# A change to a kernel

A Trainium2 kernel in raw Bass. Each change is traced through the code before it is run; then its result is given, and at the end why.

## The inputs

The reference program's inputs, by name, type and shape:

~~~text
L0_attn_u: float32 [4, 1024, 256]
L0_attn_log_neg_real: float32 [64]
L0_attn_imag: float32 [64]
L0_attn_B_mat: float32 [64, 256]
L0_attn_C_mat: float32 [256, 64]
L0_attn_D: float32 [256]
L0_attn_gamma: float32 [256]
L0_attn_beta: float32 [256]
L0_ffn_gate_w: float32 [64, 256]
L0_ffn_gate_bias: float32 [64]
L0_ffn_eg_w: float32 [64, 128, 256]
L0_ffn_eu_w: float32 [64, 128, 256]
L0_ffn_ed_w: float32 [64, 256, 128]
L0_ffn_sg_w: float32 [256, 256]
L0_ffn_su_w: float32 [256, 256]
L0_ffn_sd_w: float32 [256, 256]
L1_attn_Wq: float32 [256, 1024]
L1_attn_bq: float32 [1024]
L1_attn_Wk: float32 [256, 1024]
L1_attn_bk: float32 [1024]
L1_attn_Wv: float32 [256, 1024]
L1_attn_bv: float32 [1024]
L1_attn_Wo: float32 [1024, 256]
L1_attn_bo: float32 [256]
L1_ffn_w_gate: int32 [768, 256]
L1_ffn_w_up: int32 [768, 256]
L1_ffn_w_down: int32 [256, 768]
~~~

## The kernel

This version passes the check below. Parts that the changes do not touch are left out, as marked.

~~~python
import math
from contextlib import ExitStack
import concourse.bass as bass
from concourse import mybir
ALU = mybir.AluOpType
ACT = mybir.ActivationFunctionType
AX = mybir.AxisListType
F32 = mybir.dt.float32
BF16 = mybir.dt.bfloat16
I32 = mybir.dt.int32
P = 128
BATCH, SEQ, D = 4, 1024, 256
T = BATCH * SEQ
NT = T // P
DC = D // P
NS = 64
E, GROUPS, TOPG, TOPK = 64, 8, 4, 6
# ... lines 18 to 23 left out
STREAM = 32
FILLS, ZERO_ROW = 16, 4 * ROW
H, C = 16, 64
# ... lines 27 to 35 left out
def view(ap, dims, offset=0):
    return bass.AP(tensor=ap.tensor, offset=ap.offset + offset, ap=[list(ap.ap[0])] + [list(d) for d in dims])
def wait(eng, sem, value):
    if isinstance(value, int) and value <= 0:
        return
    eng.wait_ge(sem, value)
def settle(eng, sem):
    eng.sem_inc(sem, 1)
class Chain:
    def __init__(self, eng, sem):
        self.eng, self.sem, self.n = eng, sem, 0
# ... lines 47 to 57 left out
    def sb(self, name, shape, dt=F32):
        return self.ctx.enter_context(self.nc.sbuf_tensor(f"{self.tag}_{name}", shape, dt))
    def ps(self, name, shape=(P, 512), dt=F32):
        return self.ctx.enter_context(self.nc.psum_tensor(f"{self.tag}_{name}", list(shape), dt))
    def sem(self, name):
        return self.ctx.enter_context(self.nc.semaphore(f"{self.tag}_{name}"))
def tokens(ap):
    return ap.rearrange("(n p) d -> p n d", p=P)
def make_constants(nc, a, k):
    k.ident = a.sb("ident", [P, P])
    k.before = a.sb("before", [P, P])
# ... lines 69 to 106 left out
def normalise_and_route(nc, k, io, scratch):
    with ExitStack() as ctx:
# ... lines 109 to 114 left out
        sel, key, top8 = a.sb("sel", [P, E, NT]), k.key, k.top8
# ... lines 116 to 127 left out
        turned, evacuated, logit_done, score_done, zeroed = (
            a.sem(s) for s in ("turned", "evac", "logit", "score", "zeroed"))
# ... lines 130 to 138 left out
        with nc.Block(no_gpsimd_drain=True) as block:
# ... lines 140 to 198 left out
            def _(pe):
# ... lines 200 to 207 left out
                for n in range(NT + 2):
                    if n < NT:
                        pe.wait_ge(xn_done, n + 1)
                        wait(pe, evacuated, n - 3)
                        for c in range(DC):
                            ins = nc.tensor.transpose(turn[n % 4][:, c, :], k.xn[:, n, c * P:(c + 1) * P], k.ident[:])
# ... lines 214 to 329 left out
def fetch_weights(k, io, sp, i, j):
    at = i + j * STREAM
    rows = io["experts"].rearrange("(e p) d -> p e d", p=P)
    fetch = sp.value_load(k.fetch[0:1, at:at + 1], min_val=0, max_val=2 * E - 1)
    sp.dma_start(k.w[j][:].unsqueeze(1), rows[:, bass.ds(fetch // 2, 1), :], cond=fetch % 2).then_inc(k.w_in[j], 16)
def recurrence_and_shared(nc, k, io, scratch):
    with ExitStack() as ctx:
# ... lines 337 to 360 left out
        HALF = SEQ // 512
        pair = lambda x, p: x[:, 2 * p:2 * p + 2, :].rearrange("p n d -> p (n d)")
        with nc.Block(no_gpsimd_drain=True) as block:
# ... lines 364 to 496 left out
            def _(pe):
                pe.wait_ge(w_in, W_ALL)
                def states_in(b):
                    for h in range(HALF):
                        n = b * HALF + h
                        wait(pe, z_free, n - 1)
                        for c in range(DC):
                            ins = nc.tensor.matmul(z[h][:], bT[:, c, :], k.xnT[:, 4 * n:4 * n + 4, c, :],
                                                   start=(c == 0), stop=(c == DC - 1))
                        ins.then_inc(z_done, 1)
                def outputs(b):
                    pe.wait_ge(hs_done, b + 1)
                    pe.wait_ge(diag_done, DC)
                    for p in range(4 * b, 4 * b + 4):
                        wait(pe, u_done, p - 1)
                        for i in range(2):
# ... lines 513 to 515 left out
                            for h in range(DC):
                                ins = nc.tensor.matmul(y[p % 2][:, i * D + h * P:i * D + (h + 1) * P], k.xnT[:, n, h, :],
                                                       diag[:, h, :], start=False, stop=(h == DC - 1),
                                                       skip_group_check=True)
                        ins.then_inc(y_done, 1)
                def up(q):
                    for i in range(NSH):
                        n = q * NSH + i
                        wait(pe, sh_done, n)
                        for dst, w in ((ups, suT), (gps, sgT)):
                            for c in range(DC):
                                ins = nc.tensor.matmul(dst[:], w[:, c, i * P:(i + 1) * P],
# ... lines 528 to 530 left out
                def down(q):
                    pe.wait_ge(sh_done, NSH * (q + 1))
                    for p in range(2 * q, 2 * q + 2):
                        wait(pe, sy_free, p - 1)
                        for u in range(2):
# ... lines 536 to 539 left out
                            ins = nc.tensor.matmul(out, k.ones[0:1, :], beta[0:1, :], start=False, stop=True,
                                                   skip_group_check=True)
# ... lines 542 to 556 left out
def routed_experts(nc, k, io, scratch):
    RING, HALF_RING = SLOT_BLOCKS // STREAM, SLOT_BLOCKS // STREAM // 2
    TURNS = STREAM
    with ExitStack() as ctx:
# ... lines 561 to 563 left out
        xT = [a.sb(f"xT{j}", [P, DC, P]) for j in range(RING)]
# ... lines 565 to 569 left out
        row = [a.sb(f"row{u}", [P, RING], I32) for u in range(2)]
# ... lines 571 to 575 left out
        turned, xT_ready, gu_done, gate_ready, hid_ready, y_done, y_ready = (
            a.sem(s) for s in ("turned", "xT", "gu", "gate", "hid", "y_done", "y_ready"))
# ... lines 578 to 582 left out
        x_in, y_out = ([a.sem(f"{s}{j}") for j in range(RING)] for s in ("x_in", "y_out"))
# ... lines 584 to 589 left out
        with nc.Block(no_gpsimd_drain=True) as block:
# ... lines 591 to 611 left out
            def _(pe):
                def turn(j, i):
                    pe.wait_ge(x_in[j], i * 16 + 16)
                    wait(pe, xT_ready, done(i, j) - 2)
                    for c in range(DC):
                        ins = nc.tensor.transpose(tr[j % 2][:, c, :], xr[:, j, c * P:(c + 1) * P], k.ident[:])
                    ins.then_inc(turned, 1)
                def up(j, i):
# ... lines 620 to 622 left out
                    for s in range(2):
                        for c in range(DC):
                            ins = nc.tensor.matmul(gu[j % 2][:, s, :], w[j][:, (2 * s + c) * P:(2 * s + c + 1) * P],
# ... lines 626 to 669 left out
            def _(dve):
# ... lines 671 to 727 left out
                def turn(i, u):
                    for j in range(RING):
                        dve.wait_ge(turned, done(i, j))
                        wait(dve, gu_done, done(i, j) - RING)
                        nc.vector.tensor_copy(xT[j][:], tr[j % 2][:]).then_inc(xT_ready, 1)
# ... lines 733 to 758 left out
            def _(sp):
                x_rows = scratch["slot_x"].rearrange("(b p) d -> p b d", p=P)
                def load_x(i, j):
                    wait(sp, turned, done(i, j) - RING)
# ... lines 763 to 792 left out
def combine(nc, k, io, scratch):
    with ExitStack() as ctx:
        a = Alloc(nc, ctx, "cmb")
        RING, TURN_RING, GROUP, LATE, DIAG = 5, 4, 4, 2, 5
# ... lines 797 to 801 left out
        xT = a.sb("xT", [P, TURN_RING, DC, P])
# ... lines 803 to 806 left out
        first_done, diag_ready, acc_done, summed, moments, pow_done, xn_done, turned, evacuated = (
            a.sem(s) for s in ("first", "diag", "acc", "summed", "moments", "pow", "xn", "turned", "evac"))
        x2_done, x2_out, bo_in, w_in, dequant = (a.sem(s) for s in ("x2", "x2_out", "bo_in", "w_in", "dequant"))
# ... lines 810 to 813 left out
        with nc.Block(no_gpsimd_drain=True) as block:
            @block.gpsimd
            def _(pool):
                c = Chain(pool, pool_step)
                for g in range(NT // GROUP):
                    pool.wait_ge(moments, (g + 1) * GROUP)
# ... lines 820 to 823 left out
            def _(dve):
# ... lines 825 to 861 left out
                def normalise(g):
                    dve.wait_ge(pow_done, g + 1)
                    for n in range(g * GROUP, (g + 1) * GROUP):
                        v.tensor_scalar(k.xn[:, n, 0:D], k.x[:, n, :], mv[:, n, 0:1], rstd[:, n:n + 1],
                                        ALU.subtract, ALU.mult).then_inc(xn_done, 1)
                    dve.wait_ge(xn_done, (g + 1) * GROUP)
                    dve.wait_ge(bo_in, 16)
                    v.tensor_tensor(k.x[:, members(g), :], k.x[:, members(g), :],
                                    view(bo[:], [[0, GROUP], [1, D]]), ALU.add).then_inc(x2_done, 1)
# ... lines 871 to 890 left out
            def _(pe):
                for n in range(NT + AFTER):
                    if n < NT:
# ... lines 894 to 896 left out
                        for j in range(DIAG):
                            ins = nc.tensor.matmul(acc[n % 2][:, 0:D], diag[n % 4][:, j, :], y[n % RING][:, j, :],
                                                   start=(j == 0), stop=(j == DIAG - 1))
                        ins.then_inc(acc_done, 1)
                    if n >= AFTER:
# ... lines 902 to 904 left out
                        for c in range(DC):
                            ins = nc.tensor.transpose(tr[i % 2][:, c, :], k.xn[:, i, c * P:(c + 1) * P], k.ident[:])
                        ins.then_inc(turned, 1)
            @block.scalar
            def _(act):
                def weigh(n):
                    wait(act, acc_done, n - 3)
                    for j in range(DIAG):
                        ins = nc.scalar.activation(diag[n % 4][:, j, :], k.ident[:], ACT.Copy,
                                                   scale=k.choice_w[:, j, n:n + 1])
                    ins.then_inc(diag_ready, 1)
                weigh(0)
                weigh(1)
                for n in range(NT + AFTER):
                    if n + 2 < NT:
                        weigh(n + 2)
                    if n >= AFTER:
                        i = n - AFTER
                        act.wait_ge(turned, i + 1)
                        wait(act, xT_out[i % TURN_RING], 16 * (i // TURN_RING))
                        nc.scalar.copy(xT[:, i % TURN_RING], tr[i % 2][:]).then_inc(evacuated, 1)
# ... lines 926 to 929 left out
            def _(sp):
# ... lines 931 to 934 left out
                def store(g):
                    sp.wait_ge(x2_done, g + 1)
                    sp.dma_start(tokens(scratch["x2"])[:, members(g), :], k.x[:, members(g), :]).then_inc(x2_out, 16)
                for n in range(RING):
                    load(n)
                sp.dma_start(bo[:], io["bo"].partition_broadcast(P)).then_inc(bo_in, 16)
# ... lines 941 to 943 left out
                def load_stage(i):
                    name, c = (("wgT", DC), ("wuT", DC), ("wdT", HT))[i]
                    sp.dma_start(stage[i][:].rearrange("p (c n) -> p c n", c=c),
                                 io[name].rearrange("(c p) n -> p c n", p=P)).then_inc(stage_in, 16)
                BIAS, STAGE, WO = {5: 0, 6: 1, 7: 2}, {9: 0, 11: 1, 13: 2}, 16
                for n in range(RING, NT):
# ... lines 950 to 954 left out
                    if n == WO:
                        sp.dma_start(k.wo[:], io["Wo"].rearrange("(c p) n -> p c n", p=P)).then_inc(w_in, 16)
                    if n % GROUP == 0 and n >= 3 * GROUP:
                        store(n // GROUP - 3)
                for g in range(NT // GROUP - 3, NT // GROUP):
                    store(g)
                sp.wait_ge(evacuated, NT)
                sp.dma_start(scratch["xT"][NT], xT[:, TURN_RING - 1].rearrange("p c t -> p (c t)")
                             ).then_inc(xT_out[TURN_RING - 1], 16)
                sp.wait_ge(x2_out, 16 * NT // GROUP)
# ... lines 965 to 967 left out
                    sp.wait_ge(xT_out[j], 16 * (NT // TURN_RING + (j == TURN_RING - 1)))
RANGE = C // 2
# ... lines 970 to 987 stand in the diff
EXP_AND_LN = "natural_log_exp_and_others"
def attention_and_ffn(nc, k, io, scratch):
    with ExitStack() as ctx:
        a = Alloc(nc, ctx, "at")
        wqkv, bias, part_rows, wo, wgT, wuT, wdT = k.wqkv, k.bias, k.part_rows, k.wo, k.wgT, k.wuT, k.wdT
# ... lines 993 to 1002 stand in the diff
        log_den, inv = (a.sb(s, [P, NB * P]) for s in ("log_den", "inv"))
        inv2 = log_den
# ... lines 1005 to 1016 stand in the diff
        kp_ready, vp_ready, mult_done, sub_done, exp_done, pv_done = (
            a.sem(s) for s in ("kp", "vp", "mult", "sub", "exp", "pv"))
        num_done, den_done, log_done, inv_ready, newton = (
            a.sem(s) for s in ("num_done", "den_done", "log_done", "inv_ready", "newton"))
        silu_done, hid_done, acc_done, y_ready, settled, zeroed = (
            a.sem(s) for s in ("silu", "hid", "acc", "y_ready", "settled", "zeroed"))
# ... lines 1023 to 1027 left out
                    tile(i * BODY + (FIRST + j), j % 2)
        def first(t):
            return isinstance(t, int) and t == 0
# ... lines 1031 to 1060 stand in the diff
            return nc.vector.tensor_tensor(out, other, keys, ALU.mult)
        with nc.Block() as block:
            @block.sync
            def _(sp):
                def load(t, u):
                    if not isinstance(t, int) or t >= 2:
                        sp.wait_ge(work_done, work_use(t - 2, "U2"))
                        settle(sp, settled)
# ... lines 1069 to 1081 stand in the diff
                    if not first(t):
                        finish(t - 1)
                load(0, 0)
                tile_loop(sp, tile)
                finish(NT - 1)
                sp.wait_ge(y_out, 16 * NT)
            @block.gpsimd
# ... lines 1089 to 1096 stand in the diff
                        nc.gpsimd.tensor_tensor(rows(m[h], FRONT), turned(k_top), rows(m[h], FRONT), ALU.mult).then_inc(max_step, 1)
                    elif step == 1:
# ... lines 1099 to 1111 stand in the diff
                            pool.wait_ge(max_step, t * 6 + (3 + 3 * unit_of(c)))
                        pool.wait_ge(mult_done, count(t, c))
                        nc.gpsimd.tensor_tensor(part(s_slot, c), part(s_slot, c), by_query(m[unit_of(c)][:], c),
                                                ALU.subtract).then_inc(sub_done, 1)
                        if c in MAXIMA_HERE:
                            maxima(t, 1, MAXIMA_HERE[c])
                        if c in MAXIMA_NEXT:
# ... lines 1119 to 1124 stand in the diff
                for t in pv_slot + s_slot:
# ... lines 1126 to 1131 stand in the diff
            def _(act):
# ... lines 1133 to 1152 stand in the diff
                    nc.scalar.copy(vv[:], source[:]).then_inc(v_out, 1)
                def keep_up(t, r, use):
                    act.wait_ge(work_done, use)
                    wait(act, hid_done, t)
# ... lines 1157 to 1167 stand in the diff
                    act.wait_ge(den_done, count(t, NCH - 1 if h else NTRI - 1))
                    wait(act, newton, n * 3)
                    nc.scalar.activation(log_den[:], den[h][:], ACT.Ln).then_inc(log_done, 1)
                    act.wait_ge(log_done, n + 1)
                    nc.scalar.activation(inv[:], log_den[:], ACT.Exp, scale=-1.0).then_inc(inv_ready, 1)
                def silu(t):
                    act.wait_ge(up_out, t * NUP + NUP)
                    wait(act, acc_done, t)
# ... lines 1176 to 1184 stand in the diff
                        act.wait_ge(sub_done, count(t, c))
                        nc.scalar.activation(part(s_slot, c), part(s_slot, c), ACT.Exp, scale=C ** -0.5
                                             ).then_inc(exp_done, 1)
# ... lines 1188 to 1194 stand in the diff
                            reciprocal(t, 0)
                        if c == KEEP_V1:
                            keep_v(t * 2 + 1, work_use(t, "V1"))
                        if c in KEEP_UP:
                            r = KEEP_UP[c]
                            keep_up(t, r, work_use(t, f"U{r}"))
                        if c == SILU:
                            silu(t)
                        if c in KEEP_K:
# ... lines 1204 to 1209 stand in the diff
                            show_k(t, u, 1)
                        if c == SHOW_K_NEXT:
                            show_k(t + 1, 1 - u, 0)
                nc.scalar.preload_act_table_set(EXP_AND_LN)
                keep_k(0, 0, 0)
# ... lines 1215 to 1220 stand in the diff
            @block.vector
            def _(dve):
                v = nc.vector
# ... lines 1224 to 1240 stand in the diff
                    if step == 0:
                        dve.wait_ge(work_done, use)
                        wait(dve, max_step, t * 6)
                        v.tensor_tensor_scan(k_top[:, cols], flat(keep_max), source[:], 0.0, ALU.add, ALU.max
                                             ).then_inc(scanned, 1)
                    else:
                        v.tensor_tensor_scan(k_low[:, cols], flat(keep_min), source[:], 0.0, ALU.add, ALU.min
                                             ).then_inc(scanned, 1)
                def divide(t, h, step):
                    n = t * 2 + h
                    if step == 0:
                        dve.wait_ge(inv_ready, n + 1)
                        v.tensor_tensor(den[h][:], den[h][:], inv[:], ALU.mult).then_inc(newton, 1)
                    elif step == 1:
                        dve.wait_ge(newton, n * 3 + 1)
                        v.scalar_tensor_tensor(out=inv2[:], in0=den[h][:], scalar=2.0, in1=inv[:],
                                               op0=ALU.subtract, op1=ALU.mult).then_inc(newton, 1)
                    else:
                        dve.wait_ge(newton, n * 3 + 2)
                        dve.wait_ge(num_done, count(t, NCH - 1 if h else NTRI - 1))
                        wait(dve, acc_done, t)
                        v.scalar_tensor_tensor(out=attnT[:, NB * h:NB * h + NB, :].rearrange("p c t -> p (c t)"),
                                               in0=num[h][:], scalar=-1.0, in1=inv2[:], op0=ALU.mult, op1=ALU.mult
                                               ).then_inc(newton, 1)
# ... lines 1265 to 1274 stand in the diff
                    for c in range(NCH):
                        if not AHEAD < c <= BACK:
                            products(t, c)
                        if AHEAD <= c < BACK:
                            products(t, c + 1)
                        if c >= LAG:
# ... lines 1281 to 1286 stand in the diff
                        if c in DIVIDE_PAST and not first(t):
                            divide(t - 1, 1, DIVIDE_PAST[c])
                        if c in DIVIDE_HERE:
                            divide(t, 0, DIVIDE_HERE[c])
                        if c == OUTPUT and not first(t):
                            output(t - 1)
                for half in range(2):
                    for step in range(2):
                        scan(0, half, step, half + 1, source=(work, first_k)[half])
                dve.wait_ge(padded, 4)
                tile_loop(dve, tile)
                for c in range(NCH - LAG, NCH):
                    times_v(NT - 1, c)
                for step in range(3):
                    divide(NT - 1, 1, step)
# ... lines 1302 to 1313 stand in the diff
                        for h in range(2):
                            tile = 2 * r + h
                            for c in range(DC):
                                ins = nc.tensor.matmul(work[:, (2 * s + h) * P:(2 * s + h + 1) * P],
                                                       w[:, c, tile * P:(tile + 1) * P], xT[u][:, c, :],
# ... lines 1319 to 1334 stand in the diff
                        wait(pe, newton, t * 6 + (3 * h - 4))
                    pe.wait_ge(exp_done, count(t, c))
                    sum_rows(den[h], s_slot, c).then_inc(den_done, 1)
                def sum_num(t, c):
                    h = unit_of(c)
                    if c in (0, NTRI):
                        wait(pe, newton, t * 6 + (3 * h - 3))
                    pe.wait_ge(pv_done, count(t, c))
                    sum_rows(num[h], pv_slot, c).then_inc(num_done, 1)
                def down(t, step):
                    if step == 0:
                        pe.wait_ge(hid_done, t + 1)
                        wait(pe, y_ready, t)
                    if step < 3:
                        for i in (2 * step, 2 * step + 1):
                            nc.tensor.matmul(misc[:, 0:D], hid[:, i // 2, i % 2, :], wdT[:, i, :], start=(i == 0),
# ... lines 1351 to 1354 left out
                    for i in (2 * step - 6, 2 * step - 5):
                        ins = nc.tensor.matmul(misc[:, 0:D], attnT[:, i, :], wo[:, i, :], start=False,
# ... lines 1357 to 1363 stand in the diff
                        up(u, 0)
                    elif c == 4:
                        pe.wait_ge(up_out, t * NUP + 1)
                        project(t + 1, 1 - u, 1, 0)
                    elif c == 8:
                        pe.wait_ge(k_out, t * 2 + 3)
                        project(t + 1, 1 - u, 1, 1)
# ... lines 1371 to 1391 stand in the diff
                        prepare(t, u, c)
                        if c:
# ... lines 1394 to 1399 stand in the diff
                            down(t, DOWN_HERE[c])
                project(0, 0, 1, 0)
                project(0, 0, 1, 1, into=first_k)
# ... lines 1403 to 1416 stand in the diff
def lay_out_shared(k, a):
    first = {"xnT": (NT, D), "bT": (DC, P), "cT": (D,), "sgT": (DC, NSH * P), "suT": (DC, NSH * P), "sdT": (NSH, D),
             "beta": (D,), "zeros": (ZERO_ROW,), "bu": (2, SEQ), "gamma": (D,)}
    last = {"wq": (DC, HC), "wk": (DC, HC), "wv": (DC, HC), "wo": (HC // P, D), "wgT": (DC, HID), "wuT": (DC, HID),
            "wdT": (HT, D), "keep_max": (H // 2, C), "keep_min": (H // 2, C)}
    sizes = lambda table: sum(math.prod(shape) for shape in table.values())
    region = a.sb("region", [P, max(sizes(first), sizes(last))])
    def carve(table):
        parts, at = [], 0
        for shape in table.values():
            part = region[:, at:at + math.prod(shape)]
# ... lines 1428 to 1433 left out
    k.wqkv = [wq, wk, wv]
    k.bias, k.part_rows = a.sb("bias", [P, 3, HC], BF16), a.sb("part_rows", [P, P], BF16)
# ... lines 1436 to 1444 left out
            k.slot = b.sb("slot", [P, NT, 8], I32)
# ... lines 1446 to 1461 left out
def kernel(**inputs):
# ... lines 1463 to 1488 left out
    io = {n: nc.dram_tensor(n, v.shape, mybir.dt.from_np(v.dtype), kind="ExternalInput").ap()
          for n, v in arrays.items()}
    io["out"] = nc.dram_tensor("out", (T, D), F32, kind="ExternalOutput").ap()
# ... lines 1492 to 1497 left out
~~~

## The check

Each version is built for the chip and then run in the instruction-level simulator with its race detector on. The run must end, and the outputs must be finite and agree with the reference within bounds. A version can fail by a data race, a semaphore race, a deadlock, NaN or inf, wrong values, a read of memory that it has not written, or a refusal by the build. The simulator fills memory that was never written with NaN and refuses most reads of bytes that still belong to an earlier tile. The race detector takes semaphore waits and drains, with what follows from them, as order. Queue order serves between TensorE's matmuls and transposes, except in the row-tile case below; on another engine it does not order a compute instruction's write after an earlier compute instruction's read, whatever the distance. It also counts as data races, when nothing orders them, two engines on one PSUM bank and 32-partition quadrant, reads included; two matmuls from different row tiles of one tiling mode into one bank and quadrant; and two Pool instructions in which different Q7 cores both read or both write the same 16 partitions, the cores being counted from each operand's start partition. A wait on an engine's compute instruction covers its earlier compute instructions. Most reads of SBUF or PSUM bytes last written under another tensor's name are refused, padding included.

## Change 1, to the kernel above

~~~diff
--- before.py
+++ after.py
@@ -970,18 +970,27 @@
 HALF = RANGE * H
 BLK = 8
 NB = RANGE // BLK
-ROWS = 4
-FRONT = (ROWS - 1) * H
-QL = FRONT + HALF
-FULL, TAIL = ROWS * HALF, 64
+TOP = BLK
+SHORT = RANGE - TOP
+REST = SHORT * H
+AW = TOP * H
+TRI = (((0, 3), (27, 5), (3, 3), (22, 5), (6, 3), (17, 5), (9, 4), (13, 4)),
+       ((0, 3), (3, 3), (6, 3), (9, 3), (12, 3), (21, 3), (18, 3), (15, 3)))
+NTRI = len(TRI[0])
+NRECT = 8
+RECT_ROWS = RANGE // NRECT
+NCH = NTRI + NRECT + len(TRI[1])
+FAR = NTRI + NRECT
+FRONT = 6 * H
+QW = (HALF, REST)
+FULL, TAIL = 3 * HALF, 64
 LEAST = 65
 HU = H // 2
-NTRI = 2 * NB
-TRI_ORDER = ((0, 7, 2, 5, 4, 3, 6, 1), (0, 1, 2, 3, 4, 7, 6, 5))
-NCH = 3 * NTRI
+GROUP = 2
+NGROUP = TOP // GROUP
 S_RING, PV_RING = 6, 4
 NUP = HT // 2
-USES = {"U0": 1, "K0": 2, "K1": 3, "V1": 4, "U1": 5, "U2": 6, "Q0": 7, "V0": 8, "Q1": 9}
+USES = {"U0": 1, "K0": 2, "K1": 3, "V1": 4, "U1": 5, "U2": 6, "Q0": 7, "QA": 8, "V0": 9, "Q1": 10}
 NWORK = len(USES)
 LAG = 3
 FIRST, BODY = 2, 10
@@ -993,10 +1002,12 @@
         keep_max, keep_min = k.keep_max, k.keep_min
         s_slot = [a.sb(f"s{i}", [P, FULL + TAIL]) for i in range(S_RING)]
         pv_slot = [a.sb(f"pv{i}", [P, FULL + TAIL]) for i in range(PV_RING)]
-        q = [a.sb(f"q{i}", [P, QL]) for i in range(2)]
-        m = [a.sb(f"m{i}", [P, QL]) for i in range(2)]
-        k_near, vv, fall = (a.sb(s, [P, HALF]) for s in ("k_near", "v", "fall"))
-        k_far = [a.sb(f"k_far{u}", [P, HALF]) for u in range(2)]
+        q = [a.sb(f"q{i}", [P, FRONT + QW[i]]) for i in range(2)]
+        m = [a.sb(f"m{i}", [P, FRONT + QW[i]]) for i in range(2)]
+        vv, fall = (a.sb(s, [P, HALF]) for s in ("v", "fall"))
+        k_all = [a.sb(f"k_all{u}", [P, C * H]) for u in range(2)]
+        top_p = a.sb("top_p", [P, C * AW])
+        top_q, top_m, top_fall, top_den = (a.sb(s, [P, AW]) for s in ("top_q", "top_m", "top_fall", "top_den"))
         k_low, k_top = (a.sb(s, [P, H * C]) for s in ("k_low", "k_top"))
         xT = [a.sb(f"xT{i}", [P, DC, P]) for i in range(2)]
         x2 = a.sb("x2", [P, D])
@@ -1005,12 +1016,13 @@
         attnT = a.sb("attnT", [P, HC // P, P])
         gu_sb = a.sb("gu_sb", [P, NUP, 2, 2, P])
         hid = a.sb("hid", [P, NUP, 2, P])
-        out_sb = a.sb("out_sb", [P, D])
         num, den = [a.ps(f"num{i}") for i in range(2)], [a.ps(f"den{i}") for i in range(2)]
         kp, vp = a.ps("kp"), a.ps("vp")
         work, misc = a.ps("work"), a.ps("misc")
         first_k, first_q, first_v = num[0], num[1], den[1]
         x2_in, y_out, padded = (a.sem(s) for s in ("x2_in", "y_out", "padded"))
+        top_kept, top_step, rows_done, top_pv, top_summed = (
+            a.sem(s) for s in ("top_kept", "top_step", "rows_done", "top_pv", "top_summed"))
         xT_in = [a.sem(f"xT_in{u}") for u in range(2)]
         work_done, k_out, q_out, v_out, up_out, scanned, max_step = (
             a.sem(s) for s in ("work_done", "k_out", "q_out", "v_out", "up_out", "scanned", "max_step"))
@@ -1031,30 +1043,35 @@
         def count(t, c):
             return t * NCH + (c + 1)
         def work_use(t, name):
-            return t * NWORK + (5 + USES[name])
+            return t * NWORK + (6 + USES[name])
         def is_rect(c):
-            return NTRI <= c < 2 * NTRI
+            return NTRI <= c < FAR
         def unit_of(c):
             return 0 if c < NTRI else 1
-        def triangle(c):
-            start = TRI_ORDER[unit_of(c)][c % NTRI] * ROWS
-            return start, (RANGE - start) * H
+        def lines(c):
+            return RECT_ROWS if is_rect(c) else TRI[unit_of(c)][c - (FAR if unit_of(c) else 0)][1]
+        def offset(c):
+            return 0 if is_rect(c) else TRI[unit_of(c)][c - (FAR if unit_of(c) else 0)][0]
+        def margin(c):
+            left = lambda x: (QW[unit_of(c)] // H - offset(c) - x) % BLK
+            return 0 if is_rect(c) else max([0] + [BLK // 2 - x - left(x) for x in range(lines(c) - 1) if left(x)])
+        def width(c):
+            return (QW[unit_of(c)] // H - offset(c) + margin(c)) * H
+        def first_query(c):
+            return TOP if unit_of(c) else 0
         def slot(ring, c):
             return ring[c % len(ring)]
         def part(ring, c):
-            n = HALF if is_rect(c) else triangle(c)[1]
-            return view(slot(ring, c)[:], [[n, ROWS], [1, n]], FULL - ROWS * n)
+            n, rows = width(c), lines(c)
+            return view(slot(ring, c)[:], [[n, rows], [1, n]], FULL - rows * n)
         def by_row(ap):
-            return bass.AP(tensor=ap.tensor, offset=ap.offset, ap=[ap.ap[0], ap.ap[1], [H, RANGE], [1, H]])
+            return bass.AP(tensor=ap.tensor, offset=ap.offset, ap=[ap.ap[0], ap.ap[1], [H, SHORT], [1, H]])
         def by_query(x, c):
-            if is_rect(c):
-                return view(x, [[0, ROWS], [1, HALF]], FRONT)
-            return view(x, [[-H, ROWS], [1, triangle(c)[1]]], FRONT)
+            return view(x, [[0 if is_rect(c) else -H, lines(c)], [1, width(c)]], FRONT - margin(c) * H)
         def by_key(x, c):
             if is_rect(c):
-                return view(x, [[H, ROWS], [0, RANGE], [1, H]], (c - NTRI) * ROWS * H)
-            start, n = triangle(c)
-            return view(x, [[0, ROWS], [1, n]], start * H)
+                return view(x, [[H, RECT_ROWS], [0, SHORT], [1, H]], (c - NTRI) * RECT_ROWS * H)
+            return view(x, [[0, lines(c)], [1, width(c)]], (first_query(c) + offset(c) - margin(c)) * H)
         def multiply(out, other, keys, c):
             if is_rect(c):
                 return nc.vector.tensor_tensor(by_row(out), by_row(other), keys, ALU.mult)
@@ -1069,13 +1086,12 @@
                     sp.dma_start(xT[u][:].rearrange("p c t -> p (c t)"),
                                  scratch["xT"][bass.ds(t, 1)].rearrange("o p n -> (o p) n")).then_inc(xT_in[u], 16)
                 def finish(t):
-                    wait(sp, y_ready, t)
-                    settle(sp, settled)
+                    wait(sp, y_out, 16 * t)
                     sp.dma_start(x2[:], tokens(scratch["x2"])[:, bass.ds(t, 1), :].rearrange("p o d -> p (o d)")
                                  ).then_inc(x2_in, 16)
                     sp.wait_ge(y_ready, t + 1)
                     settle(sp, settled)
-                    sp.dma_start(tokens(io["out"])[:, bass.ds(t, 1), :].rearrange("p o d -> p (o d)"), out_sb[:]
+                    sp.dma_start(tokens(io["out"])[:, bass.ds(t, 1), :].rearrange("p o d -> p (o d)"), x2[:]
                                  ).then_inc(y_out, 16)
                 def tile(t, u):
                     load(t + 1, 1 - u)
@@ -1089,8 +1105,9 @@
             def _(pool):
                 def maxima(t, h, step):
                     n = t * 2 + h
-                    turned = lambda x: view(x[:], [[-1, RANGE], [C, H]], h * RANGE + RANGE - 1)
-                    rows = lambda x, at=0: view(x[:], [[H, RANGE], [1, H]], at)
+                    count_q = QW[h] // H
+                    turned = lambda x: view(x[:], [[-1, count_q], [C, H]], h * RANGE + count_q - 1)
+                    rows = lambda x, at=0: view(x[:], [[H, count_q], [1, H]], at)
                     if step == 0:
                         pool.wait_ge(scanned, t * 4 + 4)
                         pool.wait_ge(q_out, n + 1)
@@ -1099,13 +1116,22 @@
                         nc.gpsimd.tensor_tensor(rows(fall), turned(k_low), rows(fall), ALU.mult).then_inc(max_step, 1)
                     else:
                         pool.wait_ge(max_step, n * 3 + 2)
-                        nc.gpsimd.tensor_tensor(m[h][:, FRONT:QL], m[h][:, FRONT:QL], fall[:], ALU.subtract
-                                                ).then_inc(max_step, 1)
+                        nc.gpsimd.tensor_tensor(m[h][:, FRONT:FRONT + QW[h]], m[h][:, FRONT:FRONT + QW[h]],
+                                                fall[:, 0:QW[h]], ALU.subtract).then_inc(max_step, 1)
+                def top_maxima(t):
+                    turned = lambda x: view(x[:], [[-1, TOP], [C, H]], C - 1)
+                    rows = lambda x: view(x[:], [[H, TOP], [1, H]])
+                    pool.wait_ge(scanned, t * 4 + 4)
+                    pool.wait_ge(top_kept, t + 1)
+                    nc.gpsimd.tensor_tensor(rows(top_m), turned(k_top), rows(top_m), ALU.mult).then_inc(top_step, 1)
+                    nc.gpsimd.tensor_tensor(rows(top_fall), turned(k_low), rows(top_fall), ALU.mult).then_inc(top_step, 1)
+                    pool.wait_ge(top_step, t * 3 + 2)
+                    nc.gpsimd.tensor_tensor(top_m[:], top_fall[:], top_m[:], ALU.subtract).then_inc(top_step, 1)
                 def gated(t):
                     pool.wait_ge(silu_done, t + 1)
                     nc.gpsimd.tensor_tensor(hid[:], hid[:], gu_sb[:, :, 1], ALU.mult).then_inc(hid_done, 1)
-                MAXIMA_HERE, MAXIMA_NEXT = {3: 0, 4: 1, 5: 2}, {21: 0, 22: 1, 23: 2}
-                GATED = 20
+                MAXIMA_HERE, MAXIMA_NEXT = {3: 0, 4: 1, 5: 2}, {18: 0, 19: 1, 20: 2}
+                GATED, TOP_MAXIMA = 18, 21
                 def tile(t, u):
                     for c in range(NCH):
                         if c in (0, NTRI):
@@ -1119,6 +1145,9 @@
                             maxima(t + 1, 0, MAXIMA_NEXT[c])
                         if c == GATED:
                             gated(t)
+                        if c == TOP_MAXIMA:
+                            top_maxima(t + 1)
+                nc.gpsimd.memset(top_p[:], 0.0).then_inc(zeroed, 1)
                 for h in range(2):
                     nc.gpsimd.memset(q[h][:, 0:FRONT], 0.0).then_inc(padded, 1)
                     nc.gpsimd.memset(m[h][:, 0:FRONT], 1.0e30).then_inc(padded, 1)
@@ -1126,6 +1155,7 @@
                     nc.gpsimd.memset(t[:, FULL:FULL + TAIL], 0.0).then_inc(zeroed, 1)
                 for step in range(3):
                     maxima(0, 0, step)
+                top_maxima(0)
                 pool.wait_ge(padded, 4)
                 tile_loop(pool, tile)
             @block.scalar
@@ -1133,20 +1163,40 @@
                 def keep_k(t, u, half, source=work):
                     act.wait_ge(scanned, t * 4 + (half * 2 + 2))
                     wait(act, kp_ready, t * 2 - 1)
-                    for low, dst in ((0, k_near), (RANGE, k_far[u])):
-                        ins = nc.scalar.copy(view(dst[:], [[H, RANGE], [1, HU]], half * HU),
+                    for low, at in ((0, HALF), (RANGE, 0)):
+                        ins = nc.scalar.copy(view(k_all[u][:], [[H, RANGE], [1, HU]], at + half * HU),
                                              view(source[:], [[-1, RANGE], [C, HU]], low + RANGE - 1))
                     ins.then_inc(k_out, 1)
                 def keep_q(t, h, use, source=work):
                     n = t * 2 + h
                     act.wait_ge(work_done, use)
                     past = (t - 1) * NCH + (NCH if h else NTRI)
+                    wide = QW[h]
                     wait(act, mult_done, past)
-                    nc.scalar.copy(q[h][:, FRONT:QL], source[:])
+                    nc.scalar.copy(q[h][:, FRONT:FRONT + wide], source[:, 0:wide])
                     wait(act, sub_done, past)
-                    nc.scalar.activation(m[h][:, FRONT:QL], source[:], ACT.Relu)
+                    nc.scalar.activation(m[h][:, FRONT:FRONT + wide], source[:, 0:wide], ACT.Relu)
                     wait(act, max_step, n * 3)
-                    nc.scalar.activation(fall[:], source[:], ACT.Relu, scale=-1.0).then_inc(q_out, 1)
+                    nc.scalar.activation(fall[:, 0:wide], source[:, 0:wide], ACT.Relu, scale=-1.0).then_inc(q_out, 1)
+                def keep_top(t, use):
+                    act.wait_ge(work_done, use)
+                    wait(act, top_step, t * 3)
+                    nc.scalar.activation(top_q[:], work[:, 0:AW], ACT.Copy, scale=C ** -0.5)
+                    nc.scalar.activation(top_m[:], work[:, 0:AW], ACT.Relu, scale=C ** -0.5)
+                    nc.scalar.activation(top_fall[:], work[:, 0:AW], ACT.Relu, scale=-C ** -0.5).then_inc(top_kept, 1)
+                def top_rows(t, u, low, high):
+                    if low == 0:
+                        act.wait_ge(top_step, t * 3 + 3)
+                        act.wait_ge(k_out, t * 2 + 2)
+                        wait(act, top_summed, t)
+                    for n in range(low, high):
+                        row, head = divmod(n, H)
+                        ins = nc.scalar.activation(view(top_p[:], [[AW, C - row]], row * AW + n),
+                                                   view(k_all[u][:], [[H, C - row]], row * H + head), ACT.Exp,
+                                                   bias=top_m[:, n:n + 1], scale=top_q[:, n:n + 1],
+                                                   accum_out=top_den[:, n:n + 1])
+                        if n % (GROUP * H) == GROUP * H - 1:
+                            ins.then_inc(rows_done, 1)
                 def keep_v(n, use, source=work):
                     act.wait_ge(work_done, use)
                     wait(act, vp_ready, n)
@@ -1157,11 +1207,14 @@
                     nc.scalar.copy(gu_sb[:, r].rearrange("p s h t -> p (s h t)"), work[:]).then_inc(up_out, 1)
                 def show_k(t, u, h):
                     act.wait_ge(k_out, t * 2 + 2)
-                    wait(act, mult_done, t * NCH + h * 2 * NTRI)
-                    nc.scalar.copy(kp[:], (k_far[u] if h else k_near)[:]).then_inc(kp_ready, 1)
+                    wait(act, mult_done, t * NCH + h * FAR)
+                    at = 0 if h else HALF
+                    nc.scalar.copy(kp[:], k_all[u][:, at:at + HALF]).then_inc(kp_ready, 1)
                 def show_v(t, h):
                     act.wait_ge(v_out, t * 2 + (h + 1))
-                    wait(act, pv_done, t * NCH + h * 2 * NTRI)
+                    wait(act, pv_done, t * NCH + h * FAR)
+                    if h:
+                        act.wait_ge(top_pv, t * 2 * NGROUP + NGROUP)
                     nc.scalar.copy(vp[:], vv[:]).then_inc(vp_ready, 1)
                 def reciprocal(t, h):
                     n = t * 2 + h
@@ -1176,9 +1229,10 @@
                     nc.scalar.activation(hid[:], gu_sb[:, :, 0], ACT.Silu).then_inc(silu_done, 1)
                     nc.scalar.preload_act_table_set(EXP_AND_LN)
                 SHOW_V, SHOW_K_FAR, SHOW_K_NEXT = {1: 0, 17: 1}, 13, 21
-                KEEP_Q1, KEEP_V1, KEEP_Q0, KEEP_V0 = 0, 13, 19, 22
+                KEEP_Q1, KEEP_V1, KEEP_Q0, KEEP_TOP, KEEP_V0 = 0, 13, 16, 17, 18
                 SUMS_PAST, SUMS_HERE = 2, 14
-                KEEP_UP, SILU = {4: 0, 15: 1, 17: 2}, 18
+                KEEP_UP, SILU = {4: 0, 14: 1, 15: 2}, 16
+                ROWS_AT = [8] * 16
                 KEEP_K = {8: 0, 12: 1}
                 def tile(t, u):
                     for c in range(NCH):
@@ -1188,7 +1242,7 @@
                         if c in SHOW_V:
                             show_v(t, SHOW_V[c])
                         if c == KEEP_Q1:
-                            keep_q(t, 1, t * NWORK + 5)
+                            keep_q(t, 1, t * NWORK + 6)
                         if c == SUMS_PAST and not first(t):
                             reciprocal(t - 1, 1)
                         if c == SUMS_HERE:
@@ -1204,6 +1258,10 @@
                             keep_k(t + 1, 1 - u, KEEP_K[c])
                         if c == KEEP_Q0:
                             keep_q(t + 1, 0, work_use(t, "Q0"))
+                        if c == KEEP_TOP:
+                            keep_top(t + 1, work_use(t, "QA"))
+                        if c < len(ROWS_AT):
+                            top_rows(t, u, sum(ROWS_AT[:c]), sum(ROWS_AT[:c + 1]))
                         if c == KEEP_V0:
                             keep_v(t * 2 + 2, work_use(t, "V0"))
                         if c == SHOW_K_FAR:
@@ -1215,6 +1273,8 @@
                 keep_k(0, 0, 1, source=first_k)
                 keep_q(0, 0, 3, source=first_q)
                 keep_v(0, 4, source=first_v)
+                keep_top(0, 5)
+                act.wait_ge(zeroed, 1)
                 show_k(0, 0, 0)
                 tile_loop(act, tile)
                 reciprocal(NT - 1, 1)
@@ -1224,17 +1284,23 @@
                 def products(t, c):
                     if c in (0, NTRI):
                         dve.wait_ge(q_out, t * 2 + (1 + unit_of(c)))
-                    if c in (0, 2 * NTRI):
-                        dve.wait_ge(kp_ready, t * 2 + (1 + c // (2 * NTRI)))
+                    if c in (0, FAR):
+                        dve.wait_ge(kp_ready, t * 2 + (1 + c // FAR))
                     wait(dve, den_done, count(t, c - S_RING))
                     wait(dve, pv_done, count(t, c - S_RING))
                     multiply(part(s_slot, c), by_query(q[unit_of(c)][:], c), by_key(kp[:], c), c).then_inc(mult_done, 1)
                 def times_v(t, c):
                     dve.wait_ge(exp_done, count(t, c))
-                    if c in (0, 2 * NTRI):
-                        dve.wait_ge(vp_ready, t * 2 + (1 + c // (2 * NTRI)))
+                    if c in (0, FAR):
+                        dve.wait_ge(vp_ready, t * 2 + (1 + c // FAR))
                     wait(dve, num_done, count(t, c - PV_RING))
                     multiply(part(pv_slot, c), part(s_slot, c), by_key(vp[:], c), c).then_inc(pv_done, 1)
+                def top_times_v(t, far, g):
+                    dve.wait_ge(rows_done, t * NGROUP + (g + 1))
+                    at = (0 if far else RANGE) * AW + g * GROUP * H
+                    piece = view(top_p[:], [[AW, RANGE], [H, GROUP], [1, H]], at)
+                    v.tensor_tensor(piece, piece, view(vp[:], [[H, RANGE], [0, GROUP], [1, H]]), ALU.mult
+                                    ).then_inc(top_pv, 1)
                 def scan(t, half, step, use, source=work):
                     flat = lambda x: x[:].rearrange("p h c -> p (h c)")
                     cols = slice(half * HALF, (half + 1) * HALF)
@@ -1265,10 +1331,11 @@
                 def output(t):
                     dve.wait_ge(acc_done, t + 1)
                     dve.wait_ge(x2_in, 16 * (t + 1))
-                    wait(dve, y_out, 16 * t)
-                    v.tensor_tensor(out_sb[:], misc[:, 0:D], x2[:], ALU.add).then_inc(y_ready, 1)
+                    v.tensor_tensor(x2[:], misc[:, 0:D], x2[:], ALU.add).then_inc(y_ready, 1)
                 SCAN = {8: (0, 0), 9: (0, 1), 12: (1, 0), 13: (1, 1)}
-                DIVIDE_PAST, DIVIDE_HERE = {5: 0, 6: 1, 7: 2}, {20: 0, 21: 1, 22: 2}
+                DIVIDE_PAST, DIVIDE_HERE = {5: 0, 6: 1, 7: 2}, {17: 0, 18: 1, 19: 2}
+                TOP_V = {7: ((0, 0),), 11: ((0, 1),), 15: ((0, 2),), 18: ((0, 3),),
+                         19: ((1, 0), (1, 1)), 20: ((1, 2), (1, 3))}
                 OUTPUT = 14
                 AHEAD, BACK = 3, 8
                 def tile(t, u):
@@ -1281,6 +1348,8 @@
                             times_v(t, c - LAG)
                         elif not first(t):
                             times_v(t - 1, NCH + c - LAG)
+                        for far, g in TOP_V.get(c, ()):
+                            top_times_v(t, far, g)
                         if c in SCAN:
                             half, step = SCAN[c]
                             scan(t + 1, half, step, work_use(t, f"K{half}"))
@@ -1302,12 +1371,12 @@
                 output(NT - 1)
             @block.tensor
             def _(pe):
-                def project(t, u, which, half, into=work):
+                def project(t, u, which, half, into=work, low=0, high=HALF):
                     pe.wait_ge(xT_in[u], 8 * (t - u) + 16)
-                    cols = slice(half * HALF, half * HALF + HALF)
+                    cols, out = slice(half * HALF + low, half * HALF + high), into[:, 0:high - low]
                     for c in range(DC):
-                        nc.tensor.matmul(into[:], xT[u][:, c, :], wqkv[which][:, c, cols], start=(c == 0), stop=False)
-                    nc.tensor.matmul(into[:], part_rows[:], bias[:, which, cols], start=False, stop=True
+                        nc.tensor.matmul(out, xT[u][:, c, :], wqkv[which][:, c, cols], start=(c == 0), stop=False)
+                    nc.tensor.matmul(out, part_rows[:], bias[:, which, cols], start=False, stop=True
                                      ).then_inc(work_done, 1)
                 def up(u, r):
                     for s, w in ((0, wgT), (1, wuT)):
@@ -1319,16 +1388,29 @@
                                                        start=(c == 0), stop=(c == DC - 1))
                     ins.then_inc(work_done, 1)
                 def sum_rows(dst, ring, c):
-                    buf, n = slot(ring, c), HALF if is_rect(c) else triangle(c)[1]
-                    for x in range(ROWS):
-                        late = 0 if is_rect(c) else x * H
+                    buf, n, rows = slot(ring, c), width(c), lines(c)
+                    block = first_query(c) // BLK
+                    for x in range(rows):
+                        late = 0 if is_rect(c) else (x + margin(c)) * H
                         for b in range(math.ceil((n - late) / P)):
-                            at = FULL - (ROWS - x) * n + late + b * P
+                            at = FULL - (rows - x) * n + late + b * P
                             wide = max(LEAST, min(P, n - late - b * P))
-                            ins = nc.tensor.matmul(dst[0:wide, b * P:(b + 1) * P], buf[:, at:at + wide], k.ident[:],
+                            ins = nc.tensor.matmul(dst[0:wide, (block + b) * P:(block + b + 1) * P],
+                                                   buf[:, at:at + wide], k.ident[:],
                                                    start=(c in (0, NTRI) and x == 0 and b == 0), stop=False,
                                                    is_transpose=True, skip_group_check=True)
                     return ins
+                def sum_top_den(t):
+                    pe.wait_ge(rows_done, t * NGROUP + NGROUP)
+                    nc.tensor.matmul(den[1][:, 0:P], top_den[:], k.ident[:], start=False, stop=False,
+                                     is_transpose=True, skip_group_check=True)
+                def sum_top_num(t, far):
+                    pe.wait_ge(top_pv, t * 2 * NGROUP + (NGROUP + NGROUP * far))
+                    for key in range(0 if far else RANGE, RANGE if far else C):
+                        ins = nc.tensor.matmul(num[1][:, 0:P], top_p[:, key * AW:(key + 1) * AW], k.ident[:],
+                                               start=False, stop=False, is_transpose=True, skip_group_check=True)
+                    if far:
+                        ins.then_inc(top_summed, 1)
                 def sum_den(t, c):
                     h = unit_of(c)
                     if c in (0, NTRI):
@@ -1357,7 +1439,8 @@
                                                stop=(i == HC // P - 1))
                     if step == 6:
                         ins.then_inc(acc_done, 1)
-                DOWN_HERE, DOWN_PAST = {20: 0, 21: 1, 22: 2, 23: 3}, {2: 4, 5: 5, 8: 6}
+                DOWN_HERE, DOWN_PAST = {18: 0, 19: 1, 20: 2}, {1: 3, 2: 4, 5: 5, 8: 6}
+                TOP_NUM, TOP_DEN = {18: 0, 21: 1}, 19
                 def prepare(t, u, c):
                     if c == 2:
                         pe.wait_ge(q_out, t * 2 + 2)
@@ -1371,21 +1454,24 @@
                     elif c == 12:
                         pe.wait_ge(k_out, t * 2 + 4)
                         project(t, u, 2, 1)
-                    elif c == 14:
+                    elif c == 13:
                         pe.wait_ge(v_out, t * 2 + 2)
                         up(u, 1)
-                    elif c == 15:
+                    elif c == 14:
                         pe.wait_ge(up_out, t * NUP + 2)
                         up(u, 2)
-                    elif c == 17:
+                    elif c == 15:
                         pe.wait_ge(up_out, t * NUP + 3)
                         project(t + 1, 1 - u, 0, 0)
-                    elif c == 19:
+                    elif c == 16:
                         pe.wait_ge(q_out, t * 2 + 3)
+                        project(t + 1, 1 - u, 0, 1, low=0, high=AW)
+                    elif c == 17:
+                        pe.wait_ge(top_kept, t + 2)
                         project(t + 1, 1 - u, 2, 0)
-                    elif c == 22:
+                    elif c == 18:
                         pe.wait_ge(v_out, t * 2 + 3)
-                        project(t + 1, 1 - u, 0, 1)
+                        project(t + 1, 1 - u, 0, 1, low=AW)
                 def tile(t, u):
                     for c in range(NCH):
                         sum_den(t, c)
@@ -1394,6 +1480,10 @@
                             sum_num(t, c - 1)
                         elif not first(t):
                             sum_num(t - 1, NCH - 1)
+                        if c in TOP_NUM:
+                            sum_top_num(t, TOP_NUM[c])
+                        if c == TOP_DEN:
+                            sum_top_den(t)
                         if c in DOWN_PAST and not first(t):
                             down(t - 1, DOWN_PAST[c])
                         if c in DOWN_HERE:
@@ -1403,14 +1493,16 @@
                 project(0, 0, 0, 0, into=first_q)
                 project(0, 0, 2, 0, into=first_v)
                 pe.wait_ge(k_out, 1)
-                project(0, 0, 0, 1)
+                project(0, 0, 0, 1, low=0, high=AW)
+                pe.wait_ge(top_kept, 1)
+                project(0, 0, 0, 1, low=AW)
                 pe.wait_ge(k_out, 2)
                 pe.wait_ge(q_out, 1)
                 pe.wait_ge(v_out, 1)
-                pe.wait_ge(zeroed, PV_RING + S_RING)
+                pe.wait_ge(zeroed, PV_RING + S_RING + 1)
                 tile_loop(pe, tile)
                 sum_num(NT - 1, NCH - 1)
-                for step in range(4, 7):
+                for step in range(3, 7):
                     down(NT - 1, step)
 class Shared:
     pass
~~~

### Trace

1. Hunks in order.
 - Constants: two triangle tables, NRECT=8, NCH=24, FAR=16, FRONT=96, QW=(512,384), FULL=1536, NWORK=10 with a new use "QA".
 - SBUF: narrower q/m, `k_all` replaces near/far, new `top_p`, `top_q`, `top_m`, `top_fall`, `top_den`; `out_sb` goes. Five new semaphores.
 - Helpers: `lines`, `offset`, `margin`, `width`, `part`, `by_query`, `by_key`.
 - SP: `finish` waits on `y_out` and stores x2.
 - Pool: narrower maxima, `top_maxima`, `top_p` memset.
 - ACT: `keep_k` into `k_all`, `keep_top`, `top_rows`, `show_v` also on `top_pv`.
 - DVE: `top_times_v`; `output` in place on x2.
 - PE: partial projections, `sum_rows` with block and margin, `sum_top_den`, `sum_top_num`, down step 3 moved.

2. Do the triangles cover every diagonal? Unit 0 has (0,3),(3,3),(6,3),(9,4),(13,4),(17,5),(22,5),(27,5), which is 0..31. Unit 1 has eight threes, 0..23, for 24 queries. Position j of line x is query j-margin-x and key first_query+offset-margin+j, so the diagonal is offset+x. Keys end at row 32 in both units. Coverage is exact.

3. Do the views stay in bounds? Margins, unit 0: offset 22 gives 2, 13 gives 1, 6 gives 2, the others 0. Unit 1: offset 6 gives 2, 15 gives 3, 21 gives 1. The largest lines-1+margin is 4+2=6 rows, equal to FRONT/H=6. The largest slot use is 32*3=96 rows, or 24*4=96 for rectangles; FULL/16=96. It fits exactly.

4. Does the 65-column minimum pick up real values? `wide = max(LEAST, ...)` overruns by at most 65-16*left. The next line begins with x+1+margin padded rows, and margin >= 4-x-left gives at least 5 rows in all. The last line overruns into TAIL, 49 of 64 zeros for left=1. Pads hold exp of about -1e30, thus 0. No foreign value enters.

5. Top queries' layout. `k_all` row r is key 63-r: `(0, HALF), (RANGE, 0)` with descending source. Query row r at columns 16r.. is c=63-r, and `turned` starts at C-1. Causal keys are rows r..63, matching `[[H, C - row]]` at `row * H + head`. The bias is fall*k_low - m*k_top, minus the true maximum, with C**-0.5 already inside both. `rest` uses 32+24-1=55 downwards. Values agree.

6. `top_p` holes (key row < query row) are read by DVE and PE. `nc.gpsimd.memset(top_p[:], 0.0).then_inc(zeroed, 1)` is the first zeroed increment, and ACT waits for 1 before `top_rows`. DVE follows through `rows_done`, PE through PV_RING+S_RING+1=11. Later tiles keep the zeros, since 0*v=0.

7. `rows_done` rises at n=31,63,95,127, four per tile. DVE at c=7 wants 4t+1, met at ACT c=3; c=18 wants 4t+4, met at ACT c=15. Near pieces take `vp` before far: `show_v(t,1)` waits `top_pv` 8t+4, reached at DVE c=18. Far pieces at c=19,20 follow `times_v(16)`, which waits `vp_ready`. The next `show_v` waits pv_done 24(t+1), issued after them on DVE. The bank is ordered.

8. Can ACT overwrite `top_q` while its own rows still read it? ACT queue order does not close this. The chain is `top_rows` through c=15, `keep_q(t+1,0)` incrementing `q_out` at c=16, PE waiting 2t+3 before QA, and `keep_top` waiting QA at c=17. The wait covers earlier ACT work.

9. `k_all[1-u]` is rewritten in tile t at c=8. Its last readers were `top_rows(t-1)` up to c=15. `keep_k` waits kp_ready 2t+1, incremented by `show_k(t,0)` at c=21 of tile t-1, after those readers. `top_p` and `top_den` reuse waits top_summed t, from PE c=21 after near sums at 18 and den at 19. For `k_top`, `scan` waits max_step 6(t+1), issued on Pool after `top_maxima(t)`.

10. Work numbering. Prologue uses: K0 1, K1 2, Q0 3, V0 4, QA 5, Q1 6; `keep_top(0, 5)` and t*NWORK+6 fit. In the tile: U0 c=2, K0 4, K1 8, V1 12, U1 13, U2 14, Q0 15, QA 16, V0 17, Q1 18, as in USES. PE's gates on reuse of `work` at c=16, 17 and 18 are `q_out`, `top_kept`, `v_out` in that order. Each previous reader is waited on.

11. PSUM bits. Block 0 of num[1] and den[1] is written with start=False. The Trainium skill's PSUM page says the first matmul's start clears the bank on its quadrants, and clear bits make the next write overwrite. c=8 starts 128 wide, so all four quadrants clear; top sums begin at c=18 and 19. num_done and den_done for c=23 cover both. No stale partial enters.

12. Cycle? ACT c=17 waits DVE c=18, which needs num_done(11), den_done(12), exp 15 and rows 4t+4, all earlier. PE c=17 waits `top_kept` from ACT c=17. PE c=18 waits V0's copy at ACT c=18 and hid_done from Pool c=18, whose silu is at ACT c=16. ACT c=21 waits product 23, needing den_done(17). The order advances.

13. x2: `wait(sp, y_out, 16 * t)` keeps the reload behind the store of t-1, and DVE waits x2_in. The settle before the reload is gone, but the completed store itself followed y_ready. Only one store is in flight, so 16t is unambiguous. One PSUM input to VectorE is legal. Down step 3 at c=1 precedes steps 4..6; its wait is in left-out lines.

14. Space. Slots save 20480, q/m save 256, `out_sb` 1024; `top_p` adds 32768, small tiles 2048, `k_all` 2048. Net +15104 bytes. Printed attention tiles sum to 148480 and the last-table region to about 55296 if HT=6. Bias and part_rows add 6400, making at least 210176 of about 212,800. Constants on left-out lines must fit in at most about 2,600; `ident` and `before` take 1024. The total cannot be finished here.

15. No printed access lacks an order. The riskiest new one is `keep_top` over `top_q`, closed by PE's `q_out` wait before QA. What remains is the tight space, a possible build refusal. The forecast is a pass.

Verdict before the run: it passes the check (chance of passing: 72 in 100).

### Result

The version passed the check. It also gave the right result on a Trainium2 chip.

## Why change 1 passed

A near version failed with a data race:

~~~text
RaceCondition: Single-core race (core 0)
WRITE(at_s0) without proper synchronization with prior op READ(at_s0) which is PE instruction #2869, but this WRITE is only synchronized with PE instructions through #2856.
Prior Instruction I-21897 :  PE Matmult wait:S[at_exp]>=19 out=[dt.float32@at_den1_set+128:[[512, 128], [1, 128]]] in=[dt.float32@k_ident_set:[[128, 128], [1, 128]], dt.float32@at_s0_set+256:[[1600, 128], [1, 128]]] start_tensor_calc=False stop_tensor_calc=False is_transpose=True tile_size=(128, 128) tile_position=(0, 0) 
[cut]
~~~

From that version to this one (the hunks that bear on the fault; 7 others are left out):

~~~diff
--- before.py
+++ after.py
@@ -976,5 +976,5 @@
 AW = TOP * H
 TRI = (((0, 3), (27, 5), (3, 3), (22, 5), (6, 3), (17, 5), (9, 4), (13, 4)),
-       ((0, 4), (18, 6), (4, 4), (13, 5), (8, 5)))
+       ((0, 3), (3, 3), (6, 3), (9, 3), (12, 3), (21, 3), (18, 3), (15, 3)))
 NTRI = len(TRI[0])
 NRECT = 8
~~~

The easiest thing to break was ring reuse across tiles. `slot` picks `ring[c % len(ring)]` and restarts at c=0 in each tile. `products` waits for `count(t, c - S_RING)`, which counts straight across tiles. The two agree only if `NCH` is a multiple of 6, and `PV_RING` needs a multiple of 4.

The second row of `TRI` here has eight entries, so `NCH` = 8+8+8 = 24. For `products(1, 0)` the wait is 24-5 = 19, which covers chunk 18, the last user of s0. For `times_v(1, 0)` it is 24-3 = 21, chunk 20, the last user of pv0.

The near version's row had five entries: `NCH` = 21. Its `products(1, 0)` waited for `den_done` 16, chunk 15, while s0 was last used by chunk 18. The message fits: `S[at_exp]>=19` is chunk 18, offset `(4, 4)`; width 320 gives 1536-4*320 = 256, the printed read of `at_s0_set+256`. The message does not name the writer; `products(1, 0)` is likely. Cover through #2856, later than chunk 15, likely came from another wait chain.

The deciding rule is the checker's: a write on another engine needs a wait that covers the earlier read. The modulus comes from the code. The near version on a chip: not run.

The trace in hindsight. One detail of step 1 is false: it calls `q` and `m` narrower, but `q[0]` and `m[0]` grow from 560 to 608 columns (`FRONT` 48 to 96), and only index 1 shrinks, to 480; step 14's saving of 256 bytes over both pairs is right. The pass forecast rested on many closed orders, chiefly steps 7 to 12, but not on the one the near run exposes. Step 1 records "NCH=24" and step 12 uses den_done(12) and den_done(17) inside a tile; no step divides 24 by 6 and 4 or follows a slot into the next tile. Step 15 therefore picked `keep_top` as the riskiest access, while the ring wrap was left unexamined. The result settles step 14's open space total, which depended on left-out constants and an assumed `HT`, and step 13's wait for down step 3, which stands in left-out lines.

To carry over. When a change alters the number of chunks per tile, check that it stays a multiple of every ring length whose slot index restarts per tile while its reuse wait counts across tiles.
